# Multi-head attention over context and own tokens, then routed expert layer

A Trainium2 kernel in raw Bass, and a series of changes to it. Each change is traced through the code, then its result is given.

The attention part runs 32 quads of four heads, one quad per `step`, with the stages of neighbouring quads overlapped. The tensor engine writes row-maximum products into two double banks, value products into `pv_ps`, and everything else into a ring of three PSUM banks whose units are listed in `turns`. `free_bank` holds each unit until the unit three turns earlier has been drained, as counted by the semaphore in `taken`. The scalar engine does the exponentials and most copies out of PSUM, the vector engine the maxima and normalization, gpsimd the splits and value layout, and the sync queue most of the DMAs. A second part sends rows through their experts in slots; explicit semaphores order every engine.

## The inputs

The reference program's inputs, by name, type and shape:

~~~text
x: float32 [8, 256, 128]
ctx_2048: float32 [8, 512, 256]
L0_xattn_w_qkv: float32 [384, 128]
L0_xattn_w_proj: float32 [128, 128]
L0_xattn_b_proj: float32 [128]
L0_ffn_conf_w: float32 [8, 128]
L0_ffn_conf_b: float32 [8]
L0_ffn_gate_w: float32 [8, 512, 128]
L0_ffn_up_w: float32 [8, 512, 128]
L0_ffn_down_w: float32 [8, 128, 512]
L0_ffn_wealth: float32 [8]
~~~

## The kernel

This version passes the check below. Parts that the changes do not touch are left out, as marked.

~~~python
from contextlib import ExitStack
import numpy as np
import concourse.bass as bass
from concourse import mybir
F32 = mybir.dt.float32
F32R = mybir.dt.float32r
I32 = mybir.dt.int32
ALU = mybir.AluOpType
ACT = mybir.ActivationFunctionType
AX = mybir.AxisListType
P = 128
B, N, C = 8, 256, 128
NC_ = 512
HEADS, D = 16, 8
QT = N // P
CT = NC_ // P
KT = CT + QT
KEYS = KT * P
TILES = B * QT
G = 4
T = HEADS // G
QUADS = B * T
ROWS = 32
SCALE = float(D) ** -0.5
EPS = 1e-5
E, I = 8, 512
IC = I // P
BANK = 512
def wait_for(engine, sem, value):
    if not isinstance(value, int) or value > 0:
        engine.wait_ge(sem, value)
def layernorm(vec, act, src, dst, stats, aggr, rstd, done):
    stats_in, aggr_in, std_in, rstd_in, norm_out = done
    def vector_stats():
        for i in range(TILES):
            vec.bn_stats(stats[:, i, :], src[:, i, :])\
               .then_inc(stats_in, 1)
        for i in range(TILES):
            vec.wait_ge(stats_in, i + 1)
            vec.bn_aggr(aggr[:, i, :], stats[:, i, :]).then_inc(aggr_in, 1)
    def scalar_std(eps):
        act.wait_ge(aggr_in, TILES)
        act.activation(rstd[:, 0, :], aggr[:, :, 1], ACT.Sqrt, bias=eps, scale=1.0).then_inc(std_in, 1)
    def vector_norm(i, first=False):
        if first:
            vec.wait_ge(std_in, 1)
            vec.reciprocal(rstd[:, 1, :], rstd[:, 0, :]).then_inc(rstd_in, 1)
            vec.wait_ge(rstd_in, 1)
        vec.tensor_scalar(dst[:, i, :], src[:, i, :], aggr[:, i, 0:1], rstd[:, 1, i:i + 1],
                          ALU.subtract, ALU.mult).then_inc(norm_out, 1)
    return vector_stats, scalar_std, vector_norm
XUNITS = 2 * KT
MUNITS = G + G // 2
GROUPS = 6
OWN = NC_
RING = 3
PAIR = G // 2
TILE = P // 2
STEP = 4
MAX_ROW = 3
def attend(nc, m, d):
    with ExitStack() as ctx:
        sem = lambda name: ctx.enter_context(nc.semaphore(name))
        sb = lambda name, shape, dt=F32: ctx.enter_context(nc.sbuf_tensor(name, shape, dt))
        psum = lambda name, banks=1: ctx.enter_context(nc.psum_tensor(name, [P, banks * BANK], F32))
# ... lines 66 to 73 left out
        v_filled, v_copied = sem("v_filled"), sem("v_copied")
        ctx_split, own_split, own_first = sem("ctx_split"), sem("own_split"), sem("own_first")
        bias_added = sem("bias_added")
        rows_in, max_in = [sem(f"rows_in{t}") for t in range(T)], [sem(f"max_in{t}") for t in range(T)]
        values_ready = sem("values_ready")
        max_filled, max_done, rowmax_ready, split_max = sem("max_filled"), sem("max_done"), sem("rowmax_ready"), sem("split_max")
        maxT_filled, maxT_copied = sem("maxT_filled"), sem("maxT_copied")
        exp_filled, exp_done = sem("exp_filled"), sem("exp_done")
        pv_filled, pv_copied = sem("pv_filled"), sem("pv_copied")
        out_filled, rsum_ready, out_done = sem("out_filled"), sem("rsum_ready"), sem("out_done")
        attnT_filled, attnT_copied = sem("attnT_filled"), sem("attnT_copied")
        proj_filled, proj_done = sem("proj_filled"), sem("proj_done")
        stats, aggr = sb("ln1_stats_sb", [P, TILES, 6]), sb("ln1_aggr_sb", [P, TILES, 2])
        warm = sb("warm", [P, 2])
        rstd = sb("ln1_rstd_sb", [P, 2, TILES])
        xn, xnT = sb("xn", [P, TILES, C]), sb("xnT", [P, N])
        wqkv, wproj, bias = sb("wqkv", [P, 3 * C]), sb("wproj", [P, C]), sb("bias", [P, C])
        ident_r = sb("ident_r", [P, P], F32R)
        raw = sb("raw", [P, 2, NC_ + 2 * N])
        parts = sb("parts", [P, 2, 2, NC_ + 2 * N], F32R)
        keys = sb("keys", [P, T, KEYS], F32R)
        masked = sb("masked", [P, 2, 2, PAIR, N])
        head_hot, mask = sb("head_hot", [P, HEADS]), sb("mask", [P, PAIR])
        blocks = sb("blocks", [P, T, PAIR, N], F32R)
        ctx_v, own_v = sb("ctx_v_sb", [P, 2, CT, C]), sb("own_v", [P, 2, QT, C])
        value_cols = sb("value_cols", [P, T, KT, G, ROWS])
        max_part, rowmax = sb("max_part", [P, 2, 2, 2, PAIR, QT]), sb("rowmax", [P, 2, G, QT])
        maxes, maxT = sb("maxes", [P, 2, QT, P], F32R), sb("maxT", [2 * G, 2, N], F32R)
        probs = [sb(f"probs{i}", [P, KT, G, N]) for i in range(2)]
        pv_sb, rsum = sb("pv_sb", [P, N]), sb("rsum", [P, 2, QT, G, 1])
        attn, attnT = sb("attn", [P, QT, C]), sb("attnT", [P, QT, P])
        max_ps = [psum(f"max_ps{i}", 2) for i in range(2)]
        ring_ps = [psum(f"ring_ps{i}") for i in range(RING)]
        pv_ps = psum("pv_ps")
        parts_f, keys_f, blocks_f, maxT_f = [a[:].bitcast(F32) for a in (parts, keys, blocks, maxT)]
        FIRST = 2 * QT
        block = ctx.enter_context(nc.Block())
        def steps(step):
            for s in range(-2, QUADS + 2):
                step(s, *divmod(s, T))
        has_scores = lambda s: 0 <= s < QUADS
        turns = [("xT", 0), ("kq", 0), ("v", 0), ("xT", 1)]
        for s in range(-2, QUADS + 2):
            b, r = divmod(s, T)
            later = 0 <= b < B - 2
            turns += [("exp", s * XUNITS + u) for u in range(4) if has_scores(s)]
            turns += [("max", s + 1)] if has_scores(s + 1) else []
            turns += [("proj", b - 1)] if r == 1 and b >= 1 else [("kq", b + 2)] if r == 2 and b + 2 < B else []
            turns += [("exp", s * XUNITS + u) for u in range(4, 8) if has_scores(s)]
            turns += [("out", s - 1)] if 1 <= s <= QUADS else []
            turns += [("exp", s * XUNITS + u) for u in range(8, XUNITS) if has_scores(s)]
            turns += [("attnT", b - 1)] if r == 0 and b >= 1 else [("xT", b + 2)] if r == 1 and later else \
                [("v", b + 2)] if r == 2 and b + 2 < B else []
        turn = {unit: n for n, unit in enumerate(turns)}
        taken = {"exp": (exp_done, 1), "max": (maxT_copied, 1), "out": (out_done, 1), "attnT": (attnT_copied, 1),
                 "proj": (proj_done, 1), "xT": (xt_copied, 1), "kq": (kq_copied, 2), "v": (v_copied, 1)}
        def bank(kind, index):
            return ring_ps[turn[kind, index] % RING]
        def free_bank(pe, kind, index):
            n = turn[kind, index]
            if n >= RING:
                before, count = turns[n - RING]
                sem, parts_each = taken[before]
                pe.wait_ge(sem, parts_each * (count + 1))
            return ring_ps[n % RING]
        def load_keysT(engine, c):
            engine.dma_start(raw[:, c % 2, 0:NC_], d["ctx_kT"][c]).then_inc(keysT_in[c % 2], 16)
        def spread_blocks(engine, q):
            c, t = divmod(q, T)
            for j, part in enumerate((0, 0, 1)):
                engine.dma_start(blocks_f[j::STEP, t], masked[ROWS * t:ROWS * (t + 1), c % 2, part])\
                      .then_inc(rows_in[t], 16)
        def mask_queries(engine, c, part):
            spread = [P, PAIR, N]
            return engine.tensor_tensor(masked[:, c % 2, part],
                                        parts_f[:, c % 2, part, KEYS:KEYS + N].unsqueeze(1).to_broadcast(spread),
                                        mask[:].unsqueeze(2).to_broadcast(spread), ALU.mult)
        rows_spread = lambda q: 16 * (6 + 7 * (q // T))
        @block.sync
        def _(sp):
            def load_values(c):
                sp.dma_start(ctx_v[:, c % 2], d["ctx_v"][c].rearrange("(t p) f -> p t f", p=P)).then_inc(values_in[c % 2], 16)
            def spread_rows(q):
                c, t = divmod(q, T)
                high, rest = parts_f[:, c % 2, 0], parts_f[:, c % 2, 1]
                head = slice(ROWS * t, ROWS * (t + 1))
                for j, part in enumerate((high, rest, high)):
                    sp.dma_start(keys_f[j::STEP, t, :], part[head, 0:KEYS]).then_inc(rows_in[t], 16)
                if q:
                    spread_blocks(sp, q)
                if c:
                    sp.dma_start(blocks_f[MAX_ROW::ROWS, t], blocks_f[MAX_ROW + STEP::ROWS, t])\
                      .then_inc(rows_in[t], 16)
            x_view = d["x"].rearrange("b (t p) c -> p (b t) c", p=P)
# ... lines 168 to 171 left out
            load_values(0)
            sp.dma_start(bias[:], d["b_proj"].rearrange("(a c) -> a c", a=1).to_broadcast([P, C])).then_inc(bias_in, 16)
            sp.dma_start(wproj[:], d["w_projT"]).then_inc(proj_in, 16)
            load_values(1)
# ... lines 176 to 183 left out
            def step(s, b, r):
                if r == 0 and 0 <= b < B - 2:
                    sp.wait_ge(ctx_split, 2 * b + 2)
                    load_keysT(sp, b + 2)
                if r == 1 and 0 <= b < B - 2:
                    sp.wait_ge(values_ready, 2 * T * (b + 1))
                    load_values(b + 2)
                if has_scores(s + 1):
                    sp.wait_ge(maxT_copied, s + 2)
                    q = (s + 1) % T
                    sp.dma_start(blocks_f[MAX_ROW::ROWS, q], maxT_f[:, (s + 1) % 2, :]).then_inc(max_in[q], 16)
                if 4 <= s < 4 + 2 * E:
                    e, (w, src) = (s - 4) % E, ((m.gate, "gateT"), (m.up, "upT"))[(s - 4) // E]
                    sp.dma_start(w[:, e, :], d[src][e]).then_inc(m.gate_up_in, 16)
                if has_scores(s) and s + T < QUADS:
                    c = (s + T) // T
                    sp.wait_ge(ctx_split, 2 * c + 2)
                    sp.wait_ge(own_split, 4 * c)
                    sp.wait_ge(exp_filled, (s + 1) * XUNITS)
                    spread_rows(s + T)
            steps(step)
        @block.gpsimd
        def _(pool):
            heads = lambda ap: ap.rearrange("p k (g d) -> p k g d", d=D)
            def split(done, before, c, cols):
                pool.tensor_copy(parts[:, c % 2, 0, cols], raw[:, c % 2, cols]).then_inc(done, 1)
                pool.wait_ge(done, before + 1)
                pool.tensor_tensor(parts[:, c % 2, 1, cols], raw[:, c % 2, cols], parts[:, c % 2, 0, cols], ALU.subtract)\
                    .then_inc(done, 1)
            def split_context(c):
                pool.wait_ge(keysT_in[c % 2], 16 * (c // 2 + 1))
                if c >= 2:
                    for t in range(T):
                        pool.wait_ge(rows_in[t], rows_spread(T * (c - 2)))
                split(ctx_split, 2 * c, c, slice(0, NC_))
            def split_own(c):
                pool.wait_ge(kq_copied, 2 * c + 2)
                split(own_split, 4 * c - 4, c, slice(OWN, OWN + 2 * N))
                for part in range(2):
                    pool.wait_ge(own_split, 4 * c - 3 + part)
                    mask_queries(pool, c, part).then_inc(own_split, 1)
            def fill_values(q):
                c, t = divmod(q, T)
                cols = slice(G * D * t, G * D * (t + 1))
                if t == 0:
                    pool.wait_ge(values_in[c % 2], 16 * (c // 2 + 1))
                    pool.wait_ge(v_copied, c + 1)
                pool.tensor_copy(value_cols[:, t, 0:CT, :, 0:D], heads(ctx_v[:, c % 2, :, cols])).then_inc(values_ready, 1)
                pool.tensor_copy(value_cols[:, t, CT:KT, :, 0:D], heads(own_v[:, c % 2, :, cols])).then_inc(values_ready, 1)
            def add_bias(c):
                pool.wait_ge(norm_out, QT * (c + 1))
                tiles = m.x[:, QT * c:QT * (c + 1), :]
                pool.tensor_tensor(tiles, tiles, bias[:].unsqueeze(1).to_broadcast([P, QT, C]), ALU.add)\
                    .then_inc(bias_added, 1)
            pool.memset(m.eps[:], EPS).then_inc(const_done, 1)
            pool.memset(m.ident[:], 0.0).then_inc(ident_zero, 1)
            pool.wait_ge(ident_zero, 1)
            pool.affine_select(out=m.ident[:], in_=m.ident[:], compare_op=ALU.not_equal, fill=1.0, base=0,
                               pattern=[[-1, P]], channel_multiplier=1).then_inc(ident_done, 1)
            for t in range(T):
                pool.memset(blocks[:, t].bitcast(F32), 0.0).then_inc(blocks_zero, 1)
            split_context(0)
            pool.wait_ge(ident_done, 1)
            pool.tensor_copy(ident_r[:], m.ident[:]).then_inc(ident_done, 1)
            pool.memset(maxes[:].bitcast(F32), 0.0).then_inc(maxes_const, 1)
            pool.memset(m.ones[:], 1.0)
            pool.memset(value_cols[:, :, :, :, D:D + 1], 1.0).then_inc(values_const, 1)
            pool.memset(value_cols[:, :, :, :, D + 1:ROWS], 0.0).then_inc(values_const, 1)
            split_context(1)
            for q in range(3):
# ... lines 254 to 256 left out
            def step(s, b, r):
                if has_scores(s + 1):
                    par, q = (s + 1) % 2, s + 1
                    slots = maxes[:, par, :, 0:2 * G].rearrange("p q (a h g) -> p a h g q", a=2, h=2)
                    all_max = rowmax[:, par].rearrange("p (a g) q -> p a g q", a=2)
                    pool.wait_ge(rowmax_ready, q + 1)
                    if q == 0:
                        pool.wait_ge(maxes_const, 1)
                    if q >= 2:
                        pool.wait_ge(maxT_filled, q - 1)
                    pool.tensor_copy(slots[:, :, 0], all_max).then_inc(split_max, 1)
                    pool.wait_ge(split_max, 2 * q + 1)
                    pool.tensor_tensor(slots[:, :, 1], all_max, slots[:, :, 0], ALU.subtract).then_inc(split_max, 1)
                if 0 <= s and s + 3 < QUADS:
                    wait_for(pool, pv_filled, s)
                    fill_values(s + 3)
                if r == 3 and b == -1:
                    split_own(1)
                    add_bias(0)
                    add_bias(1)
                if 0 <= b < B - 2:
                    if r == 1:
                        add_bias(b + 2)
                    if r == 2:
                        split_context(b + 2)
                    if r == 3:
                        split_own(b + 2)
            steps(step)
        @block.scalar
        def _(act):
            def deviation(first, last, done):
                act.wait_ge(aggr_in, last)
                act.activation(rstd[:, 0, first:last], aggr[:, first:last, 1], ACT.Sqrt, bias=m.eps[:], scale=1.0)\
                   .then_inc(std_in, 1)
            def copy_xT(c):
                act.wait_ge(xt_filled, c + 1)
                wait_for(act, v_filled, c)
                act.activation(xnT[:], bank("xT", c)[:, 0:N], ACT.Copy).then_inc(xt_copied, 1)
            def copy_keys_queries(c):
                act.wait_ge(kq_filled, c + 1)
                if c == 2:
                    act.wait_ge(own_first, 2)
                if c > 2:
                    act.wait_ge(own_split, 4 * (c - 2))
                act.activation(raw[:, c % 2, OWN:OWN + N], bank("kq", c)[:, 0:N], ACT.Copy).then_inc(kq_copied, 1)
                act.activation(raw[:, c % 2, OWN + N:OWN + 2 * N], bank("kq", c)[:, N:2 * N], ACT.Copy, scale=SCALE)\
                   .then_inc(kq_copied, 1)
            def copy_values(c):
                act.wait_ge(v_filled, c + 1)
                if c >= 2:
                    act.wait_ge(values_ready, 2 * T * (c - 1))
                act.activation(own_v[:, c % 2], bank("v", c)[:, 0:QT * C].rearrange("p (q c) -> p q c", c=C), ACT.Copy)\
                   .then_inc(v_copied, 1)
            load_keysT(act, 0)
# ... lines 311 to 313 left out
            copy_xT(0)
            copy_keys_queries(0)
            copy_values(0)
            act.wait_ge(blocks_zero, T)
            act.wait_ge(own_first, 4)
            spread_blocks(act, 0)
            copy_xT(1)
            deviation(FIRST, TILES, 2)
            act.activation(warm[:, 1:2], m.eps[:], ACT.Exp)
            def step(s, b, r):
                par = s % 2
                for u in range(XUNITS):
                    if u == 4:
                        if 1 <= s <= QUADS:
                            act.wait_ge(pv_filled, s)
                            wait_for(act, out_filled, s - 1)
                            act.activation(pv_sb[:], pv_ps[:, 0:N], ACT.Copy).then_inc(pv_copied, 1)
                        if has_scores(s + 1):
                            act.wait_ge(maxT_filled, s + 2)
                            if s + 1 >= 2:
                                act.wait_ge(max_in[(s - 1) % T], 16 * ((s - 1) // T + 1))
                            act.activation(maxT[:, (s + 1) % 2, :], bank("max", s + 1)[0:2 * G, 0:N].bitcast(F32R), ACT.Copy)\
                               .then_inc(maxT_copied, 1)
                        if r == 2 and b + 2 < B:
                            copy_keys_queries(b + 2)
                    if has_scores(s):
                        if u == 0:
                            wait_for(act, pv_filled, s - 1)
                        k, a = divmod(u, 2)
                        act.wait_ge(exp_filled, s * XUNITS + u + 1)
                        act.activation(probs[par][:, k, PAIR * a:PAIR * (a + 1)],
                                       bank("exp", s * XUNITS + u)[:].rearrange("p (g n) -> p g n", n=N), ACT.Exp).then_inc(exp_done, 1)
                if r == 0 and b >= 1:
                    act.wait_ge(attnT_filled, b)
                    wait_for(act, proj_filled, b - 1)
                    act.activation(attnT[:], bank("attnT", b - 1)[:, 0:QT * P].rearrange("p (q n) -> p q n", n=P), ACT.Copy)\
                       .then_inc(attnT_copied, 1)
                if r == 1 and 0 <= b < B - 2:
                    copy_xT(b + 2)
                if r == 2 and b + 2 < B:
                    copy_values(b + 2)
            steps(step)
        @block.vector
        def _(vec):
            def statistics(first, last):
                for i in range(first, last):
                    vec.bn_stats(stats[:, i, :], m.x[:, i, :]).then_inc(stats_in, 1)
                for i in range(first, last):
                    vec.wait_ge(stats_in, i + 1)
                    vec.bn_aggr(aggr[:, i, :], stats[:, i, :]).then_inc(aggr_in, 1)
            def inverse(first, last, count):
                vec.wait_ge(std_in, count)
                vec.reciprocal(rstd[:, 1, first:last], rstd[:, 0, first:last]).then_inc(rstd_in, 1)
                vec.wait_ge(rstd_in, count)
            def normalize_x(c):
                for i in range(QT * c, QT * (c + 1)):
                    vec.tensor_scalar(xn[:, i, :], m.x[:, i, :], aggr[:, i, 0:1], rstd[:, 1, i:i + 1],
                                      ALU.subtract, ALU.mult).then_inc(norm_out, 1)
            def reduce_unit(q, w):
                par = q % 2
                vec.wait_ge(max_filled, q * MUNITS + w + 1)
                if w < G:
                    g, i = divmod(w, QT)
                    out, bank = max_part[:, par, 0, :, g, i], max_ps[w % 2][:].rearrange("p (a n) -> p a n", n=NC_)
                else:
                    out, bank = max_part[:, par, 1, :, w - G], max_ps[w % 2][:].rearrange("p (a q n) -> p a q n", a=2, n=N)
                vec.reduce_max(out, bank, axis=AX.X).then_inc(max_done, 1)
            def row_maxima(q):
                par = q % 2
                vec.wait_ge(max_done, q * MUNITS + MUNITS)
                wait_for(vec, split_max, 2 * (q - 1))
                merged = max_part[:, par].rearrange("p k a g q -> p k (a g) q")
                vec.tensor_tensor(rowmax[:, par], merged[:, 0], merged[:, 1], ALU.max)\
                   .then_inc(rowmax_ready, 1)
            def normalize(q):
                t, par = q % T, q % 2
                quad_out = bank("out", q)[:, 0:QT * P].rearrange("p (q g k) -> p q g k", q=QT, g=G)
                vec.wait_ge(out_filled, q + 1)
                vec.reciprocal(rsum[:, par], quad_out[:, :, :, D:D + 1]).then_inc(rsum_ready, 1)
                vec.wait_ge(rsum_ready, q + 1)
                if t == 0:
                    wait_for(vec, attnT_filled, q // T)
                vec.tensor_tensor(attn[:, :, G * D * t:G * D * (t + 1)].rearrange("p q (g k) -> p q g k", g=G),
                                  quad_out[:, :, :, 0:D], rsum[:, par].to_broadcast([P, QT, G, D]), ALU.mult)\
                   .then_inc(out_done, 1)
            vec.memset(keys[:].bitcast(F32), -1.0).then_inc(rows_const, 1)
            vec.wait_ge(x_in[0], 16)
            statistics(0, FIRST)
            inverse(0, FIRST, 1)
            normalize_x(0)
            normalize_x(1)
            vec.wait_ge(x_in[1], 16)
            vec.wait_ge(ident_done, 1)
            vec.tensor_reduce(head_hot[:], m.ident[:].rearrange("p (h d) -> p h d", d=D), axis=AX.X, op=ALU.add)\
# ... lines 408 to 423 left out
            def step(s, b, r):
                for w in range(MUNITS):
                    if has_scores(s + 2):
                        reduce_unit(s + 2, w)
                    if w == 1 and r == 1 and b >= 1:
                        vec.wait_ge(proj_filled, b)
                        vec.wait_ge(bias_added, b)
                        tiles = m.x[:, QT * (b - 1):QT * b, :]
                        vec.tensor_tensor(tiles, bank("proj", b - 1)[:, 0:QT * C].rearrange("p (q c) -> p q c", c=C), tiles,
                                          ALU.add)\
                           .then_inc(proj_done, 1)
                    if w == 1 and r == 0 and 0 <= b < B - 2:
                        normalize_x(b + 2)
                    if w == 3 and 1 <= s <= QUADS:
                        normalize(s - 1)
                if has_scores(s + 2):
                    row_maxima(s + 2)
            steps(step)
        @block.tensor
        def _(pe):
            def transpose_x(c):
                pe.wait_ge(norm_out, QT * (c + 1))
                ps = free_bank(pe, "xT", c)
                for q in range(QT):
                    mm = pe.transpose(ps[:, q * P:(q + 1) * P], xn[:, QT * c + q, :], m.ident[:])
                mm.then_inc(xt_filled, 1)
            def project_keys_queries(c):
                pe.wait_ge(xt_copied, c + 1)
                ps = free_bank(pe, "kq", c)
                pe.matmul(ps[:, 0:N], wqkv[:, C:2 * C], xnT[:], start=True, stop=True)
                pe.matmul(ps[:, N:2 * N], wqkv[:, 0:C], xnT[:], start=True, stop=True).then_inc(kq_filled, 1)
            def project_values(c):
                ps = free_bank(pe, "v", c)
                for q in range(QT):
                    mm = pe.matmul(ps[:, q * C:(q + 1) * C], xnT[:, q * P:(q + 1) * P], wqkv[:, 2 * C:3 * C],
                                   start=True, stop=True)
                mm.then_inc(v_filled, 1)
            def max_half(q, w, a):
                t, rows = q % T, slice(TILE * a, TILE * (a + 1))
                if w == 0 and a:
                    pe.wait_ge(rows_in[t], rows_spread(q))
                if a:
                    wait_for(pe, max_done, q * MUNITS + w - 1)
                if w < G:
                    g, i = divmod(w, QT)
                    mm = pe.matmul(max_ps[w % 2][:, a * BANK:(a + 1) * BANK], blocks[rows, t, g, i * P:(i + 1) * P],
                                   keys[rows, t, 0:NC_], start=True, stop=True)
                else:
                    for i in range(QT):
                        first = a * BANK + i * N
                        mm = pe.matmul(max_ps[w % 2][:, first:first + N], blocks[rows, t, w - G, i * P:(i + 1) * P],
                                       keys[rows, t, NC_:KEYS], start=True, stop=True)
                if a == 0:
                    mm.then_inc(max_filled, 1)
            def transpose_maxima(q):
                pe.wait_ge(split_max, 2 * q + 2)
                ps = free_bank(pe, "max", q)[:].bitcast(F32R)
                for i in range(QT):
                    mm = pe.transpose(ps[:, i * P:(i + 1) * P], maxes[:, q % 2, i, :], ident_r[:])
                mm.then_inc(maxT_filled, 1)
            def exp_unit(q, u):
                t, (k, a) = q % T, divmod(u, 2)
                rows = slice(TILE * a, TILE * (a + 1))
                if u == 0:
                    pe.wait_ge(max_in[t], 16 * (q // T + 1))
                ps = free_bank(pe, "exp", q * XUNITS + u)
                pe.matmul(ps[:], keys[rows, t, k * P:(k + 1) * P], blocks[rows, t], start=True, stop=True)\
                  .then_inc(exp_filled, 1)
            def pv_tile(q, k):
                t = q % T
                if k == 0:
                    pe.wait_ge(values_ready, 2 * q + 2)
                    wait_for(pe, pv_copied, q)
                pe.wait_ge(exp_done, q * XUNITS + 2 * (k + 1))
                for g in range(G):
                    mm = pe.matmul(pv_ps[ROWS * g:ROWS * (g + 1), 0:N], value_cols[:, t, k, g, :],
                                   probs[q % 2][:, k, g, :], start=(k == 0), stop=(k == KT - 1))
                if k == KT - 1:
                    mm.then_inc(pv_filled, 1)
            def transpose_out(q):
                pe.wait_ge(pv_copied, q + 1)
                ps = free_bank(pe, "out", q)
                for i in range(QT):
                    mm = pe.transpose(ps[:, i * P:(i + 1) * P], pv_sb[:, i * P:(i + 1) * P], m.ident[:])
                mm.then_inc(out_filled, 1)
            def transpose_attention(b):
                pe.wait_ge(out_done, T * (b + 1))
                ps = free_bank(pe, "attnT", b)
                for i in range(QT):
                    mm = pe.transpose(ps[:, i * P:(i + 1) * P], attn[:, i, :], m.ident[:])
                mm.then_inc(attnT_filled, 1)
            def project_out(b):
                pe.wait_ge(attnT_copied, b + 1)
                ps = free_bank(pe, "proj", b)
                for i in range(QT):
                    mm = pe.matmul(ps[:, i * C:(i + 1) * C], attnT[:, i, :], wproj[:], start=True, stop=True)
                mm.then_inc(proj_filled, 1)
            pe.wait_ge(ident_done, 1)
            transpose_x(0)
            pe.wait_ge(w_in, 16)
            project_keys_queries(0)
            project_values(0)
            transpose_x(1)
            pe.wait_ge(ident_done, 2)
            pe.wait_ge(values_const, 2)
            pe.wait_ge(proj_in, 16)
            pe.wait_ge(rows_const, 1)
            def step(s, b, r):
                for i in range(GROUPS):
                    for a in range(2):
                        if has_scores(s + 2):
                            max_half(s + 2, i, 1 - a)
                        if has_scores(s):
                            exp_unit(s, 2 * i + a)
                    if i == 1:
                        if has_scores(s - 1):
                            for k in (4, 5):
                                pv_tile(s - 1, k)
                        if has_scores(s + 1):
                            transpose_maxima(s + 1)
                        if r == 1 and b >= 1:
                            project_out(b - 1)
                        if r == 2 and b + 2 < B:
                            project_keys_queries(b + 2)
                    if i in (3, 5) and has_scores(s):
                        for k in (i - 3, i - 2):
                            pv_tile(s, k)
                    if i == 3 and 1 <= s <= QUADS:
                        transpose_out(s - 1)
                    if i == 5:
                        if r == 0 and b >= 1:
                            transpose_attention(b - 1)
                        if r == 1 and 0 <= b < B - 2:
                            transpose_x(b + 2)
                        if r == 2 and b + 2 < B:
                            project_values(b + 2)
            steps(step)
class Memory:
    def __init__(self, nc, ctx):
        sb = lambda name, shape, dt=F32: ctx.enter_context(nc.sbuf_tensor(name, shape, dt))
        self.x = sb("x", [P, TILES, C])
        self.gate, self.up = sb("gate", [P, E, I]), sb("up", [P, E, I])
        self.ones = sb("ones", [P, P])
        self.eps = sb("eps_sb", [P, 1])
        self.ident = sb("ident", [P, P])
        self.gate_up_in = ctx.enter_context(nc.semaphore("gate_up_in"))
def build(nc, d, out):
    with ExitStack() as ctx:
        m = Memory(nc, ctx)
        attend(nc, m, d)
        experts(nc, m, d, out)
SLOTS = (2 * TILES * P + E * (P - 1)) // P
SLOTS_PAD = -(-SLOTS // 4) * 4
PICKS = 2 * TILES * P
VECTOR_SLOTS = 5 * TILES // 4
CHUNKS = 4
def experts(nc, m, d, out):
    with ExitStack() as ctx:
        sem = lambda name: ctx.enter_context(nc.semaphore(name))
        sb = lambda name, shape, dt=F32: ctx.enter_context(nc.sbuf_tensor(name, shape, dt))
        psum = lambda name: ctx.enter_context(nc.psum_tensor(name, [P, BANK], F32))
# ... lines 585 to 607 left out
        h_dram = nc.dram_tensor("h_rows", (TILES * P, C), F32, kind="Internal").ap()
        outs_dram = nc.dram_tensor("pick_outs", (PICKS + SLOTS_PAD * P, C), F32, kind="Internal").ap()
# ... lines 610 to 660 left out
        CONSTS = 8
# ... lines 662 to 670 left out
        def exists(i, r, shift):
            return not isinstance(i, int) or 0 <= 4 * i + r + shift < SLOTS_PAD
        def hot_slot(engine, k):
            return engine.tensor_scalar(slot_hot[:, k, :], slot_of[:], slot[:, k:k + 1], pick_id[:, k:k + 1],
                                        ALU.is_equal, ALU.mult)
        @block.sync
        def _(sp):
# ... lines 678 to 722 left out
            def load(r):
                pool.indirect_dma_start(x_in[:, r, :], None, h_dram,
                                        bass.IndirectOffsetOnAxis(ap=source_now[:, r:r + 1], axis=0))\
                    .then_inc(x_loaded[r], 16)
            def step(i, r):
                j = 4 * i + r
                before2, before1 = (r - 2) % 4, (r - 1) % 4
                if exists(i, r, 3):
                    pool.wait_ge(xT_filled, j + 1)
                    pool.wait_ge(source_copied, j + 4)
                if exists(i, r, -2):
                    pool.wait_ge(y_copied, j - 1)
                    pool.wait_ge(target_copied, j - 1)
                if exists(i, r, -5):
                    pool.wait_ge(y_stored[before1], (i + (r - 5) // 4 + 1) * 16)
                if exists(i, r, 4):
                    pool.tensor_copy(source_now[:, r:r + 1], source[:, bass.ds(j + 4, 1)]).then_inc(source_copied, 1)
                if exists(i, r, -1):
                    pool.tensor_copy(target_now[:, before1:before1 + 1], target[:, bass.ds(j - 1, 1)])\
                        .then_inc(target_copied, 1)
                if exists(i, r, 3):
                    load((r + 3) % 4)
                if exists(i, r, -2):
                    pool.indirect_dma_start(outs_dram,
                                            bass.IndirectOffsetOnAxis(ap=target_now[:, before2:before2 + 1], axis=0),
                                            y_out[:, before2, :], None).then_inc(y_stored[before2], 16)
# ... lines 749 to 755 left out
        def _(act):
            _, scalar_std, _ = layernorm(None, act, m.x, h, stats, aggr, rstd, ln)
            scalar_std(m.eps[:])
            for k in range(4):
                act.wait_ge(ht_filled, k + 1)
                act.activation(hT[:, k * BANK:(k + 1) * BANK], t_ps[k % 2][:], ACT.Copy).then_inc(ht_copied, 1)
            act.wait_ge(logits_done, 1)
            act.activation(bids[:], z[:], ACT.Sigmoid).then_inc(conf_done, 1)
            act.wait_ge(gap_ready, 2)
            act.activation(weight[:], gap[:], ACT.Sigmoid).then_inc(weights_done, 1)
            def step(i, r):
                j = 4 * i + r
                if exists(i, r, 0):
                    act.wait_ge(gate_filled, j + 1)
                    wait_for(act, act_done, j - 1)
                    act.activation(silu[:, r % 2, :], gate_ps[r % 2][:], ACT.Silu).then_inc(silu_done, 1)
                if exists(i, r, -1):
                    act.wait_ge(actT_filled, j)
                    wait_for(act, y_filled, j - 2)
                    act.activation(hiddenT[:, (r - 1) % 2], at_ps[(r - 1) % 2][:].rearrange("p (c n) -> p c n", n=P),
                                   ACT.Copy).then_inc(actT_copied, 1)
            slots(act, step, SLOTS_PAD + 1)
            n = TILES // CHUNKS
# ... lines 779 to 784 left out
        def _(vec):
# ... lines 786 to 792 left out
            vec.wait_ge(logits_filled, 1)
            over_tiles = lambda ap: ap.unsqueeze(1).to_broadcast([P, TILES, E])
            vec.tensor_tensor(z[:], up_ps[1][:, 0:TILES * E].rearrange("p (t e) -> p t e", e=E),
                              over_tiles(conf_all[:, 0, :]), ALU.add).then_inc(logits_done, 1)
            steps = [0]
            def then(op):
                steps[0] += 1
                op.then_inc(route, 1)
                vec.wait_ge(route, steps[0])
            vec.wait_ge(conf_done, 1)
            then(vec.tensor_tensor(bids[:], bids[:], over_tiles(conf_all[:, 1, :]), ALU.mult))
            pairs = [P, TILES, E, E]
            this, other = bids[:].unsqueeze(3).to_broadcast(pairs), bids[:].unsqueeze(2).to_broadcast(pairs)
# ... lines 806 to 855 left out
            then(vec.tensor_tensor(token[:], found[:], second[:], ALU.subtract))
            vec.tensor_scalar(source[:], token[:], -1.0, 0.0, ALU.add, ALU.max).then_inc(sources_ready, 1)
            def copy_xT(j, r):
                vec.wait_ge(xT_filled, j + 1)
                wait_for(vec, up_filled, j - 1)
                vec.tensor_copy(xT[:, r % 2, :], xT_ps[:, 0:P]).then_inc(xT_copied, 1)
            def step(i, r):
                j = 4 * i + r
                if exists(i, r, 0):
                    vec.wait_ge(silu_done, j + 1)
                    vec.wait_ge(up_filled, j + 1)
                    wait_for(vec, actT_filled, j - 1)
                    vec.tensor_tensor(hidden[:, r % 2, :], up_ps[r % 2][:], silu[:, r % 2, :], ALU.mult)\
                       .then_inc(act_done, 1)
                if exists(i, r, 1):
                    copy_xT(j + 1, r + 1)
                if exists(i, r, -2):
                    vec.wait_ge(y_filled, j - 1)
                    if not isinstance(i, int) or j >= 6:
                        vec.wait_ge(y_stored[(r - 2) % 4], (i if r >= 2 else i - 1) * 16)
                    vec.tensor_copy(y_out[:, (r - 2) % 4, :], y_ps[:, 0:C]).then_inc(y_copied, 1)
            copy_xT(0, 0)
            slots(vec, step, SLOTS_PAD + 2)
            for t in range(TILES):
# ... lines 880 to 883 left out
                for k in range(2):
                    if k:
                        vec.wait_ge(summed, 2 * t + 1)
                    vec.scalar_tensor_tensor(m.x[:, t, :], y_in[:, k, t, :], weight[:, k, t, :], m.x[:, t, :],
                                             ALU.mult, ALU.add).then_inc(summed, 1)
        @block.tensor
        def _(pe):
            def logits(k):
                for i in range(4 * k, 4 * k + 4):
                    mm = pe.matmul(up_ps[1][:, i * E:(i + 1) * E], hT[:, i * P:(i + 1) * P], conf_w[:], start=True, stop=True)
                return mm
# ... lines 895 to 933 left out
            def expert(j):
                return pe.value_load(table[0:1, bass.ds(j, 1)], min_val=0, max_val=E - 1)
            def transpose_x(i, r, shift):
                j, r4 = 4 * i + r + shift, (r + shift) % 4
                pe.wait_ge(x_loaded[r4], (i + (r + shift) // 4) * 16 + 16)
                wait_for(pe, xT_copied, j)
                pe.transpose(xT_ps[:, 0:P], x_in[:, r4, :], m.ident[:]).then_inc(xT_filled, 1)
            def step(i, r):
                j = 4 * i + r
                if exists(i, r, 0):
                    e = expert(j)
                    pe.wait_ge(xT_copied, j + 1)
                    wait_for(pe, silu_done, j - 1)
                    pe.matmul(gate_ps[r % 2][:], xT[:, r % 2, :], m.gate[:, bass.ds(e, 1), :].rearrange("p a i -> p (a i)"),
                              start=True, stop=True).then_inc(gate_filled, 1)
                    wait_for(pe, act_done, j - 1)
                    pe.matmul(up_ps[r % 2][:], xT[:, r % 2, :], m.up[:, bass.ds(e, 1), :].rearrange("p a i -> p (a i)"),
                              start=True, stop=True).then_inc(up_filled, 1)
                if exists(i, r, 1):
                    transpose_x(i, r, 1)
                if exists(i, r, -2):
                    e = expert(j - 2)
                    pe.wait_ge(actT_copied, j - 1)
                    wait_for(pe, y_copied, j - 2)
                    for c in range(IC):
                        mm = pe.matmul(y_ps[:, 0:C], hiddenT[:, r % 2, c, :],
                                       down[:, bass.ds(e, 1), c, :].rearrange("p a h -> p (a h)"),
                                       start=(c == 0), stop=(c == IC - 1))
                    mm.then_inc(y_filled, 1)
                if exists(i, r, -1):
                    pe.wait_ge(act_done, j)
                    wait_for(pe, actT_copied, j - 2)
                    for c in range(IC):
                        mm = pe.transpose(at_ps[(r - 1) % 2][:, c * P:(c + 1) * P],
                                          hidden[:, (r - 1) % 2, c * P:(c + 1) * P], m.ident[:])
                    mm.then_inc(actT_filled, 1)
            transpose_x(0, 0, 0)
            slots(pe, step, SLOTS_PAD + 2)
def kernel(x, ctx_2048, L0_xattn_w_qkv, L0_xattn_w_proj, L0_xattn_b_proj, L0_ffn_conf_w, L0_ffn_conf_b,
# ... lines 973 to 984 left out
    d = {k: nc.dram_tensor(f"{k}_dram", a.shape, mybir.dt.from_np(a.dtype), kind="ExternalInput").ap() for k, a in arrays.items()}
    out = nc.dram_tensor("out_dram", (B, N, C), F32, kind="ExternalOutput").ap()
# ... lines 987 to 990 left out
~~~

## The check

Each version is built for the chip and then run in the instruction-level simulator with its race detector on. The run must end, and the outputs must be finite and agree with the reference within bounds. A version can fail by a data race (a PSUM bank conflict among them), a semaphore race, a deadlock, NaN or inf, wrong values, a read of memory that it has not written, or a refusal by the build. The simulator fills memory that was never written with NaN and refuses most reads of bytes that still belong to an earlier tile.

## Change 1, to the kernel above

~~~diff
--- before.py
+++ after.py
@@ -116,9 +116,10 @@
         for s in range(-2, QUADS + 2):
             b, r = divmod(s, T)
             later = 0 <= b < B - 2
-            turns += [("exp", s * XUNITS + u) for u in range(4) if has_scores(s)]
+            turns += [("exp", s * XUNITS + u) for u in range(2) if has_scores(s)]
+            turns += [("proj", b - 1)] if r == 1 and b >= 1 else [("kq", b + 2)] if r == 2 and b + 2 < B else []
+            turns += [("exp", s * XUNITS + u) for u in range(2, 4) if has_scores(s)]
             turns += [("max", s + 1)] if has_scores(s + 1) else []
-            turns += [("proj", b - 1)] if r == 1 and b >= 1 else [("kq", b + 2)] if r == 2 and b + 2 < B else []
             turns += [("exp", s * XUNITS + u) for u in range(4, 8) if has_scores(s)]
             turns += [("out", s - 1)] if 1 <= s <= QUADS else []
             turns += [("exp", s * XUNITS + u) for u in range(8, XUNITS) if has_scores(s)]
@@ -324,6 +325,8 @@
                 par = s % 2
                 for u in range(XUNITS):
                     if u == 4:
+                        if r == 2 and b + 2 < B:
+                            copy_keys_queries(b + 2)
                         if 1 <= s <= QUADS:
                             act.wait_ge(pv_filled, s)
                             wait_for(act, out_filled, s - 1)
@@ -334,8 +337,6 @@
                                 act.wait_ge(max_in[(s - 1) % T], 16 * ((s - 1) // T + 1))
                             act.activation(maxT[:, (s + 1) % 2, :], bank("max", s + 1)[0:2 * G, 0:N].bitcast(F32R), ACT.Copy)\
                                .then_inc(maxT_copied, 1)
-                        if r == 2 and b + 2 < B:
-                            copy_keys_queries(b + 2)
                     if has_scores(s):
                         if u == 0:
                             wait_for(act, pv_filled, s - 1)
@@ -530,24 +531,18 @@
             pe.wait_ge(rows_const, 1)
             def step(s, b, r):
                 for i in range(GROUPS):
+                    if i == 1:
+                        if r == 1 and b >= 1:
+                            project_out(b - 1)
+                        if r == 2 and b + 2 < B:
+                            project_keys_queries(b + 2)
+                    if i == 2 and has_scores(s + 1):
+                        transpose_maxima(s + 1)
                     for a in range(2):
                         if has_scores(s + 2):
                             max_half(s + 2, i, 1 - a)
                         if has_scores(s):
                             exp_unit(s, 2 * i + a)
-                    if i == 1:
-                        if has_scores(s - 1):
-                            for k in (4, 5):
-                                pv_tile(s - 1, k)
-                        if has_scores(s + 1):
-                            transpose_maxima(s + 1)
-                        if r == 1 and b >= 1:
-                            project_out(b - 1)
-                        if r == 2 and b + 2 < B:
-                            project_keys_queries(b + 2)
-                    if i in (3, 5) and has_scores(s):
-                        for k in (i - 3, i - 2):
-                            pv_tile(s, k)
                     if i == 3 and 1 <= s <= QUADS:
                         transpose_out(s - 1)
                     if i == 5:
@@ -557,6 +552,12 @@
                             transpose_x(b + 2)
                         if r == 2 and b + 2 < B:
                             project_values(b + 2)
+                    if i == 1 and has_scores(s - 1):
+                        for k in (4, 5):
+                            pv_tile(s - 1, k)
+                    if i in (3, 5) and has_scores(s):
+                        for k in (i - 3, i - 2):
+                            pv_tile(s, k)
             steps(step)
 class Memory:
     def __init__(self, nc, ctx):
~~~

The change moves "proj" and "kq" ahead of the third "exp" unit in `turns`, and shifts the matching tensor-engine calls, the pv_tile calls and copy_keys_queries on the scalar engine. Two things are to be checked: whether the tensor engine calls free_bank in exactly the order of `turns`, and whether every free_bank wait is met by a drain that does not itself depend on later tensor-engine work.

For a full step `turns` now lists two "exp" units, then "proj" or "kq", two "exp", "max", four "exp", "out", four "exp", and last "attnT", "xT" or "v". Group `i` issues `exp_unit` 2i and 2i + 1. `project_out` and `project_keys_queries` stand before the units of i = 1, `transpose_maxima` before those of i = 2, `transpose_out` after those of i = 3, and the last kind after those of i = 5. `pv_tile` never calls `free_bank`. Each call therefore meets its own turn.

With `RING = 3`, "max" takes over the bank of "kq" at r == 2 and of "proj" at r == 1. `copy_keys_queries` now runs ahead of `act.wait_ge(maxT_filled, s + 2)` and needs only `kq_filled` and older `own_first` or `own_split` counts. "proj" is drained at w == 1, after max units 0 and 1, issued at i = 0 and 1. The `pv_sb` copy needs `pv_tile` 4 and 5, issued at i = 1, before `transpose_maxima`. "exp" 10 needs `out_done`, fed by `transpose_out` at i = 3. Every drain rests on work already issued.

Verdict: it passes the check.

Result: the version passed the check.

## Change 2, on top of change 1

~~~diff
--- before.py
+++ after.py
@@ -80,7 +80,7 @@
         maxT_filled, maxT_copied = sem("maxT_filled"), sem("maxT_copied")
         exp_filled, exp_done = sem("exp_filled"), sem("exp_done")
         pv_filled, pv_copied = sem("pv_filled"), sem("pv_copied")
-        out_filled, rsum_ready, out_done = sem("out_filled"), sem("rsum_ready"), sem("out_done")
+        out_filled, out_copied, rsum_ready, out_done = sem("out_filled"), sem("out_copied"), sem("rsum_ready"), sem("out_done")
         attnT_filled, attnT_copied = sem("attnT_filled"), sem("attnT_copied")
         proj_filled, proj_done = sem("proj_filled"), sem("proj_done")
         stats, aggr = sb("ln1_stats_sb", [P, TILES, 6]), sb("ln1_aggr_sb", [P, TILES, 2])
@@ -100,7 +100,8 @@
         max_part, rowmax = sb("max_part", [P, 2, 2, 2, PAIR, QT]), sb("rowmax", [P, 2, G, QT])
         maxes, maxT = sb("maxes", [P, 2, QT, P], F32R), sb("maxT", [2 * G, 2, N], F32R)
         probs = [sb(f"probs{i}", [P, KT, G, N]) for i in range(2)]
-        pv_sb, rsum = sb("pv_sb", [P, N]), sb("rsum", [P, 2, QT, G, 1])
+        pv_sb, out_sb = sb("pv_sb", [P, N]), sb("out_sb", [P, QT, G, ROWS])
+        rsum, minus_one = sb("rsum", [P, QT, G, 1]), sb("minus_one", [P, 1])
         attn, attnT = sb("attn", [P, QT, C]), sb("attnT", [P, QT, P])
         max_ps = [psum(f"max_ps{i}", 2) for i in range(2)]
         ring_ps = [psum(f"ring_ps{i}") for i in range(RING)]
@@ -236,6 +237,17 @@
                 tiles = m.x[:, QT * c:QT * (c + 1), :]
                 pool.tensor_tensor(tiles, tiles, bias[:].unsqueeze(1).to_broadcast([P, QT, C]), ALU.add)\
                     .then_inc(bias_added, 1)
+            def normalize(q):
+                t = q % T
+                pool.wait_ge(out_copied, q + 1)
+                if t == 0:
+                    wait_for(pool, attnT_filled, q // T)
+                pool.tensor_tensor(rsum[:], out_sb[:, :, :, D:D + 1], minus_one[:].unsqueeze(1).unsqueeze(1).to_broadcast([P, QT, G, 1]), ALU.pow).then_inc(rsum_ready, 1)
+                pool.wait_ge(rsum_ready, q + 1)
+                pool.tensor_tensor(attn[:, :, G * D * t:G * D * (t + 1)].rearrange("p q (g k) -> p q g k", g=G),
+                                   out_sb[:, :, :, 0:D], rsum[:].to_broadcast([P, QT, G, D]), ALU.mult)\
+                    .then_inc(out_done, 1)
+            pool.memset(minus_one[:], -1.0)
             pool.memset(m.eps[:], EPS).then_inc(const_done, 1)
             pool.memset(m.ident[:], 0.0).then_inc(ident_zero, 1)
             pool.wait_ge(ident_zero, 1)
@@ -271,6 +283,8 @@
                 if 0 <= s and s + 3 < QUADS:
                     wait_for(pool, pv_filled, s)
                     fill_values(s + 3)
+                if 1 <= s <= QUADS:
+                    normalize(s - 1)
                 if r == 3 and b == -1:
                     split_own(1)
                     add_bias(0)
@@ -344,6 +358,11 @@
                         act.wait_ge(exp_filled, s * XUNITS + u + 1)
                         act.activation(probs[par][:, k, PAIR * a:PAIR * (a + 1)],
                                        bank("exp", s * XUNITS + u)[:].rearrange("p (g n) -> p g n", n=N), ACT.Exp).then_inc(exp_done, 1)
+                    if u == 7 and 1 <= s <= QUADS:
+                        act.wait_ge(out_filled, s)
+                        wait_for(act, out_done, s - 1)
+                        act.activation(out_sb[:], bank("out", s - 1)[:, 0:QT * P].rearrange("p (q g k) -> p q g k", q=QT, g=G),
+                                       ACT.Copy).then_inc(out_copied, 1)
                 if r == 0 and b >= 1:
                     act.wait_ge(attnT_filled, b)
                     wait_for(act, proj_filled, b - 1)
@@ -386,17 +405,6 @@
                 merged = max_part[:, par].rearrange("p k a g q -> p k (a g) q")
                 vec.tensor_tensor(rowmax[:, par], merged[:, 0], merged[:, 1], ALU.max)\
                    .then_inc(rowmax_ready, 1)
-            def normalize(q):
-                t, par = q % T, q % 2
-                quad_out = bank("out", q)[:, 0:QT * P].rearrange("p (q g k) -> p q g k", q=QT, g=G)
-                vec.wait_ge(out_filled, q + 1)
-                vec.reciprocal(rsum[:, par], quad_out[:, :, :, D:D + 1]).then_inc(rsum_ready, 1)
-                vec.wait_ge(rsum_ready, q + 1)
-                if t == 0:
-                    wait_for(vec, attnT_filled, q // T)
-                vec.tensor_tensor(attn[:, :, G * D * t:G * D * (t + 1)].rearrange("p q (g k) -> p q g k", g=G),
-                                  quad_out[:, :, :, 0:D], rsum[:, par].to_broadcast([P, QT, G, D]), ALU.mult)\
-                   .then_inc(out_done, 1)
             vec.memset(keys[:].bitcast(F32), -1.0).then_inc(rows_const, 1)
             vec.wait_ge(x_in[0], 16)
             statistics(0, FIRST)
@@ -435,8 +443,6 @@
                            .then_inc(proj_done, 1)
                     if w == 1 and r == 0 and 0 <= b < B - 2:
                         normalize_x(b + 2)
-                    if w == 3 and 1 <= s <= QUADS:
-                        normalize(s - 1)
                 if has_scores(s + 2):
                     row_maxima(s + 2)
             steps(step)
~~~

The change has the scalar engine copy each "out" bank into out_sb, and moves normalize from the vector engine to gpsimd, which computes the reciprocal as a power with minus_one. Two things are to be checked: whether the memset of minus_one is ordered before normalize reads it, and whether out_done, which still frees the ring bank, can always advance without waiting on blocked tensor-engine work.

`pool.memset(minus_one[:], -1.0)` is the first instruction of the gpsimd block and carries no increment; `normalize` reads `minus_one` on the same engine. The Trainium skill (GPSIMD Engine Reference) states that core k serves partitions 16k to 16k + 15 of every instruction and starts the next one after finishing its share. A core that has finished the later memset of `m.ident` has thus finished its share of this one, and `pool.wait_ge(ident_zero, 1)` waits until that later memset is complete on all cores, so the order holds.

`transpose_out(s - 1)` is issued at i == 3. After "exp" 7 the scalar engine copies that bank under `out_filled` >= s and `out_done` >= s - 1, the count that `normalize(s - 2)` left one step earlier. Gpsimd in step s needs `rowmax_ready` s + 2 from vector step s - 1, `pv_filled` s from i == 1, `out_copied` s, and at t == 0 the "attnT" of the step before. `out_done` then reaches s, which "exp" 10 awaits at i = 5, behind all of these on the tensor queue. The same `out_done` wait ends the last read of the single `rsum` before `out_copied` admits the next power.

Verdict: it passes the check.

Result: the version passed the check.

## Change 3, to the kernel above

~~~diff
--- before.py
+++ after.py
@@ -434,8 +434,6 @@
                            .then_inc(proj_done, 1)
                     if w == 1 and r == 0 and 0 <= b < B - 2:
                         normalize_x(b + 2)
-                    if w == 3 and 1 <= s <= QUADS:
-                        normalize(s - 1)
                 if has_scores(s + 2):
                     row_maxima(s + 2)
             steps(step)
@@ -530,6 +528,13 @@
             pe.wait_ge(rows_const, 1)
             def step(s, b, r):
                 for i in range(GROUPS):
+                    if i == 1:
+                        if r == 1 and b >= 1:
+                            project_out(b - 1)
+                        if r == 2 and b + 2 < B:
+                            project_keys_queries(b + 2)
+                    if i == 2 and has_scores(s + 1):
+                        transpose_maxima(s + 1)
                     for a in range(2):
                         if has_scores(s + 2):
                             max_half(s + 2, i, 1 - a)
~~~

The change removes the vector engine's call of normalize and inserts calls of project_out, project_keys_queries and transpose_maxima before the max_half and exp_unit loop on the tensor engine. Two things are to be checked: whether each of those three functions runs once per index in the order of `turns`, and whether out_done still reaches the counts that free_bank and transpose_attention wait for.

The old calls under the second `if i == 1:`, after the loop over `a`, remain. At s = -2, `divmod` gives b = -1 and r = 2, so `project_keys_queries(1)` runs before that loop and again after it. Both calls take turn 4, which is `ring_ps[1]`, and both wait for `kq_copied` >= 2, already supplied by `copy_keys_queries(0)`. They raise `kq_filled` to 2 and then 3.

`copy_keys_queries(1)` waits for `kq_filled` >= 2, so the first call releases it. Between the calls stand only the halves of max unit 1 of quad 0, whose `wait_for` value is 0. Nothing keeps the second pair of matmuls from writing `ring_ps[1]` while the scalar engine reads it. The Trainium skill (PSUM — Partial Sum Buffer) calls such an overlap of two engines in one bank and quadrant a hardware error, so a chip is harmed too.

Without `normalize(s - 1)`, `out_done` stays at 0, and "exp" 10 of s = 1 would wait for 1 forever. That lies three steps later, so the bank conflict is met first.

Verdict: it fails with a data race.

Result: the version failed with a data race.

~~~text
PsumBankConflict: PSUM bank conflict (core 0): Activation READ(ring_ps1) and the earlier PE WRITE(ring_ps1) both use PSUM bank 5, partitions 0-31, and nothing orders them: the earlier instruction is PE instruction #16 and engine Activation is only synchronized with PE instructions through #12. Two engines may not access one 2048-byte PSUM bank within the same 32-partition quadrant at the same time, reads included and whether or not their bytes overlap (here partitions 0-127 on PE and 0-127 on Activation): the bank is one single-ported RAM per partition and the hardware does not arbitrate. On trn2 the NEFF runs to completion and NRT reports TRAINIUM_NC_ERROR_TYPE_PSUM_COLLISION (NRT_EXEC_COMPLETED_WITH_ERR, code 1004), a colliding read can return corrupted data and a colliding Activation or DVE write is mostly dropped; measured for every pairing of a PE write, an Activation read or write and a DVE read or write in one block, clean across quadrants and across banks. Order the two with a semaphore wait, or put them on different banks. (neuron-cc's scheduler fences such pairs, in a pass concourse does not run; Tile serializes the accesses to each PSUM bank.)
[cut]
~~~
